# A change to a kernel

A Trainium2 kernel in raw Bass. Each change is traced through the code before it is run; then its result is given, and at the end why.

## The inputs

From the reference program:

~~~python
kernel_name = 'mk_perceiver_d2_seqx_r4_8350c2'
~~~

The reference program's inputs, by name, type and shape:

~~~text
x: float32 [32, 32, 256]
ctx_1024: float32 [32, 257, 256]
itok_BxS_8_8191: int32 [32, 32]
itok_BxS2_1_8191: int32 [32, 257]
mask_BxSxS2_if1: int32 [32, 32, 257]
L0_xattn_W_q: float32 [256, 256]
L0_xattn_W_k: float32 [256, 256]
L0_xattn_W_v: float32 [256, 256]
L0_xattn_W_o: float32 [256, 256]
L0_attn_w_qkv: float32 [256, 768]
L0_attn_b_qkv: float32 [768]
L0_attn_w_out: float32 [256, 256]
L0_attn_b_out: float32 [256]
L0_ffn_w_gate: float32 [768, 256]
L0_ffn_w_up: float32 [768, 256]
L0_ffn_w_down: float32 [256, 768]
L1_xattn_edge_index: int32 [2, 16]
L1_xattn_Wq: float32 [256, 256]
L1_xattn_bq: float32 [256]
L1_xattn_Wk: float32 [256, 256]
L1_xattn_bk: float32 [256]
L1_xattn_Wv: float32 [256, 256]
L1_xattn_bv: float32 [256]
L1_attn_lt_w_in: float32 [768, 256]
L1_attn_lt_b_in: float32 [768]
L1_attn_lt_w_out: float32 [256, 256]
L1_attn_lt_b_out: float32 [256]
L1_attn_st_w_in: float32 [768, 256]
L1_attn_st_b_in: float32 [768]
L1_attn_st_w_out: float32 [256, 256]
L1_attn_st_b_out: float32 [256]
L1_attn_protos: float32 [8, 256]
L1_attn_fus_w: float32 [256, 512]
L1_attn_fus_b: float32 [256]
L1_ffn_router_weight: float32 [256, 8]
L1_ffn_w1: float32 [8, 256, 704]
L1_ffn_w2: float32 [8, 352, 256]
~~~

## The kernel

This version passes the check below. Parts that the changes do not touch are left out, as marked.

~~~python
from contextlib import ExitStack
import math
import numpy as np
import concourse.bass as bass
from concourse import mybir
F32 = mybir.dt.float32
I32 = mybir.dt.int32
I16 = mybir.dt.int16
BF16 = mybir.dt.bfloat16
ALU = mybir.AluOpType
ACT = mybir.ActivationFunctionType
AX = mybir.AxisListType
# ... lines 13 to 41 left out
def at_least(eng, sem, value):
    if isinstance(value, int) and value <= 0:
        return
    eng.wait_ge(sem, value)
# ... lines 46 to 169 left out
class Consts:
    def __init__(self, cst):
# ... lines 172 to 174 left out
        self.row = cst[:, C_ROW:C_ROW + 4]
# ... lines 176 to 218 left out
def distance_attention(nc, a, sb_, sem, ratio_sem, psum, bank, c, cst, x, w, loaded, x_loaded, wn, late, early):
    with ExitStack() as own:
# ... lines 221 to 262 left out
        negm_ready, p_ready = sem("negm_ready"), sem("p_ready")
        pt_full, pt_done = sem("pt_full"), [sem("pt0_done"), sem("pt1_done")]
        pv_done, keys_read = sem("pv_done"), sem("keys_read")
        var_ready, rstd_ready, xn_ready = sem("var_ready"), sem("rstd_ready"), sem("xn_ready")
# ... lines 267 to 281 left out
        with nc.Block() as block:
# ... lines 283 to 307 left out
            def _(pool):
# ... lines 309 to 311 left out
                def root(t):
                    pool.wait_ge(var_ready, t + 1)
                    nc.gpsimd.tensor_tensor(rstd[:], veps[:], c.half[:, 0:1], ALU.pow).then_inc(rstd_ready, 1)
# ... lines 315 to 327 left out
                root(0)
# ... lines 329 to 331 left out
                for n in range(N):
                    t, b = n // BT, n % BT
                    if b == 0 and t + 1 < NT:
                        root(t + 1)
# ... lines 336 to 343 left out
                    if n in (FINAL, FINAL + 1):
                        ratio.root(pool, n - FINAL)
# ... lines 346 to 348 left out
            def _(act):
# ... lines 350 to 365 left out
                def exps(n, g):
# ... lines 367 to 374 left out
                    nc.scalar.activation(prob[n % 2][:, g, :], s_sb[n % 2][:, g, :], ACT.Exp,
                                         bias=negm[:, b, g:g + 1], accum_out=esum[t % 2][:, b, g:g + 1]) \
                        .then_inc(p_ready, 1)
# ... lines 378 to 408 left out
            def _(pe):
                pe.wait_ge(cst_loaded, 16)
                def turn_x(t):
                    pe.wait_ge(xn_ready, t + 1)
# ... lines 413 to 450 left out
                def turn_p(n):
                    for j in range(2):
                        pe.wait_ge(p_ready, 4 * n + 2 * j + 2)
# ... lines 454 to 552 left out
            def _(dve):
# ... lines 554 to 557 left out
                def norm(t):
                    dve.wait_ge(rstd_ready, t + 1)
                    at_least(dve, misc_full, uses["xT", t - 1] if t > 0 else 0)
                    nc.vector.tensor_scalar(xn[:], x[:, t, :], mv[:, 0:1], rstd[:], ALU.subtract, ALU.mult) \
                        .then_inc(xn_ready, 1)
# ... lines 563 to 570 left out
                def rows_max(n):
                    b = n % BT
                    dve.wait_ge(bias_ready, 4 * n + 4)
                    at_least(dve, p_ready, 4 * (n - 2) + 4)
# ... lines 575 to 592 left out
                def copy_turned(n):
# ... lines 594 to 598 left out
                    dve.wait_ge(p_ready, 4 * n + 4)
# ... lines 600 to 604 left out
                def denominators(t):
                    dve.wait_ge(p_ready, 4 * BT * (t + 1))
# ... lines 607 to 736 left out
    return lambda lo, m, b: xT[lo:lo + 64, m, SQ * b:SQ * b + SQ]
def heads_apart(bd):
    return lambda lo, m, b: bd[lo:lo + 64, m, b, :, :].rearrange("p h k -> p (h k)")
def in_banks(scores):
    return scores[:].rearrange("p (f n) k -> p f (n k)", f=2)
def weigh_values(nc, dst, pT, vbd, c):
    for i in range(NG):
        for pair in range(2):
            for two in range(2):
                rows, n = slice(64 * pair, 64 * pair + 64), 4 * i + 2 * two
                ins = nc.tensor.matmul(
                    dst[64 * two:64 * two + 64, pair, :].rearrange("p (b n) -> p b n", b=2)[:, :, 33 * i:33 * i + 33],
                    pT[rows, n:n + 2, :].rearrange("p h q -> p (h q)"),
                    vbd[rows, 2 * (2 * (i % 2) + i // 2) + two, :, :], start=(i == 0), stop=True,
                    skip_group_check=True)
    return ins
def turn_blocks(nc, pT, prob):
    return nc.vector.transpose(pT[:].rearrange("p n q -> p (n q)"), prob[:].rearrange("p n k -> p (n k)"))
def shares(src):
    return src[:].rearrange("p j (b n) -> p (j b) n", b=2)[:, :, 0:33 * NG].rearrange("p b (i n) -> p i b n", i=NG)
def own_heads(nc, o, src, rden):
    for h in range(4):
        own, at = slice(SQ * h, SQ * h + SQ), DH * (h % 2)
        ins = nc.vector.tensor_tensor(
            o[own, :].rearrange("p (b i d) -> p i b d", b=BT, i=NG),
            shares(src)[own, :, :, at:at + DH],
            rden[own, :].rearrange("p (i b) -> p i b", b=BT).unsqueeze(3).broadcast_to([SQ, NG, BT, DH]), ALU.mult)
    return ins
def to_features(nc, oT, o):
    return nc.vector.transpose(oT[:].rearrange("p j (b q) -> p b j q", b=BT),
                               o[:].rearrange("p (b j n) -> p b j n", b=BT, j=2))
def slots(eng, step, steps=None, per=None):
    for u in (-2, -1, 0):
        step(u)
    with eng.Fori(1, NT - 3) as u:
        if steps:
            steps.enter(u, 1, per)
        step(u)
        if steps:
            steps.leave(NT - 4)
    for u in range(NT - 3, NT + 1):
        step(u)
def there(u, count=NT):
    return not isinstance(u, int) or 0 <= u < count
class RatioAttention:
    def __init__(self, nc, sb, sem, psum, bank, c, x, w, loaded):
        xn, xT = [sb(f"xn{i}", [P, D]) for i in range(2)], [sb(f"xT{i}", [P, KT, P]) for i in range(3)]
        stat, mv = sb("stat", [P, 6]), [sb(f"mv{i}", [P, 2]) for i in range(2)]
        veps, rstd = [sb(f"veps{i}", [P, 1]) for i in range(2)], [sb(f"rstd{i}", [P, 1]) for i in range(2)]
        bq2, wide, row = sb("bq2", [P, KT]), sb("wide", [P, KT, P]), sb("row", [P, D])
        qm2T, q2T = [sb(f"qm2T{i}", [P, KT, P]) for i in range(2)], [sb(f"q2T{i}", [P, KT, P]) for i in range(2)]
        kT = sb("kT", [P, KT, P])
        kbd, k2bd = ([sb(f"{name}{i}", [P, KT, BT, 4, SQ]) for i in range(2)] for name in ("kbd", "k2bd"))
        v, vbd = sb("v", [P, D]), [sb(f"vbd{i}", [P, 2 * NG, 2, 33]) for i in range(2)]
        square, inverse, num, prob, pT = ([sb(f"{name}{i}", [P, NH, SQ]) for i in range(2)]
                                          for name in ("square", "inverse", "num", "prob", "pT"))
        mx, sums, rden = sb("mx", [P, NH]), sb("sums", [P, NG * BT]), sb("rden", [P, NG * BT])
        o_own, o, oT = sb("o_own", [P, D]), sb("o", [P, D]), [sb(f"oT{i}", [P, KT, P]) for i in range(2)]
        s_banks, x_bank, qk_bank, v_bank, o_banks, y_bank = psum[:, 0:2, :], *bank[4:7], psum[:, 2:4, :], bank[7]
        eps = sb("eps", [P, 1])
        st = Steps(sem("dve_steps"))
        consts_set, marked, row_full, row_ready = sem("consts_set"), sem("marked"), sem("row_full"), sem("row_ready")
        var_ready, rstd_ready, xn_ready = sem("var_ready"), sem("rstd_ready"), sem("xn_ready")
        xT_full, xT_done, qk_full, qk_done = sem("xT_full"), sem("xT_done"), sem("qk_full"), sem("qk_done")
        k_ready, kbd_ready, k2_ready = sem("k_ready"), sem("kbd_ready"), sem("k2_ready")
        v_full, v_done, vbd_ready = sem("v_full"), sem("v_done"), sem("vbd_ready")
        s_full, s_read, inverse_ready = sem("s_full"), sem("s_read"), sem("inverse_ready")
        den_ready, ratio_ready, masked_ready = sem("den_ready"), sem("ratio_ready"), sem("masked_ready")
        sub_ready, p_ready, pT_ready = sem("sub_ready"), sem("p_ready"), sem("pT_ready")
        o_full, o_read, o_ready, oT_ready = sem("o_full"), sem("o_read"), sem("o_ready"), sem("oT_ready")
        y_full, y_done, bias_added = sem("y_full"), sem("y_done"), sem("bias_added")
        flat = [P, NH, SQ]
        ones = lambda lo, m, b: c.ones[lo:lo + 64, :]
        heads = lambda lo, m, b: c.headq[lo:lo + 64, :]
        def root(pool, n):
            pool.wait_ge(var_ready, n + 1)
            nc.gpsimd.tensor_tensor(rstd[n % 2][:], veps[n % 2][:], c.half[:, 0:1], ALU.pow).then_inc(rstd_ready, 1)
        def pool_start(pool):
            pool.wait_ge(loaded["ratio"], 16 * len(GROUPS["ratio"]))
            for i in range(2):
# ... lines 817 to 824 stand in the diff
                spread_batches(nc.gpsimd, vbd[u % 2], v, c).then_inc(vbd_ready, 1)
            if there(u + 2):
                n = u + 2
                pool.wait_ge(k_ready, n + 1)
                at_least(pool, s_full, n - 1)
# ... lines 830 to 838 stand in the diff
                pool.wait_ge(inverse_ready, n + 1)
                at_least(pool, p_ready, n - 1)
                nc.gpsimd.tensor_tensor(num[n % 2][:], square[n % 2][:], inverse[n % 2][:], ALU.mult) \
                    .then_inc(ratio_ready, 1)
                pool.wait_ge(ratio_ready, n + 1)
# ... lines 844 to 849 stand in the diff
            nc.scalar.copy(sums[:].rearrange("p (i b) -> p i b", b=BT), shares(o_banks)[:, :, :, 32])
            for h in range(4):
                mine, at = slice(SQ * h, SQ * h + SQ), DH * (h % 2)
                ins = nc.scalar.copy(o_own[mine, :].rearrange("p (b i d) -> p i b d", b=BT, i=NG),
                                     shares(o_banks)[mine, :, :, at:at + DH])
            ins.then_inc(o_read, 1)
        def act_exp(act, u):
            act.wait_ge(sub_ready, u + 1)
            at_least(act, pT_ready, u - 1)
            nc.scalar.activation(prob[u % 2][:], num[u % 2][:], ACT.Exp).then_inc(p_ready, 1)
        def act_step(act, u):
            if there(u - 1):
                act_own(act, u - 1)
            if there(u + 3):
                n = u + 3
                act.wait_ge(xT_full, n + 1)
                at_least(act, v_full, n - 2)
                nc.scalar.copy(xT[n % 3][:], x_bank[:, 0:D].rearrange("p (k t) -> p k t", k=KT)) \
                    .then_inc(xT_done, 1)
            if there(u + 1):
                act.wait_ge(kbd_ready, u + 2)
                nc.scalar.activation(k2bd[(u + 1) % 2][:], kbd[(u + 1) % 2][:], ACT.Square).then_inc(k2_ready, 1)
            if there(u + 2):
                n = u + 2
                act.wait_ge(qk_full, n + 1)
                at_least(act, kbd_ready, n)
                for m in range(KT):
                    at = P * (KT + m)
                    ins = nc.scalar.activation(kT[:, m, :], qk_bank[:, at:at + P], ACT.Identity,
                                               bias=w["ra_bqk"][:, KT + m:KT + m + 1])
                ins.then_inc(k_ready, 1)
                at_least(act, s_full, n - 1)
                for m in range(KT):
                    at = P * m
                    nc.scalar.activation(q2T[n % 2][:, m, :], qk_bank[:, at:at + P], ACT.Square,
                                         bias=w["ra_bqk"][:, m:m + 1])
                    ins = nc.scalar.activation(qm2T[n % 2][:, m, :], qk_bank[:, at:at + P], ACT.Identity,
                                               bias=bq2[:, m:m + 1], scale=-2.0)
                ins.then_inc(qk_done, 1)
            if there(u):
                act_exp(act, u)
            if there(u + 1):
                n = u + 1
                act.wait_ge(s_full, n + 1)
                at_least(act, ratio_ready, n - 1)
                nc.scalar.activation(in_banks(inverse[n % 2]), s_banks[:, :, D:2 * D], ACT.Identity, bias=eps[:]) \
                    .then_inc(den_ready, 1)
                nc.scalar.activation(in_banks(square[n % 2]), s_banks[:, :, 0:D], ACT.Square, scale=0.5) \
                    .then_inc(s_read, 1)
                act.wait_ge(v_full, n + 1)
                at_least(act, vbd_ready, n)
                nc.scalar.copy(v[:], v_bank[:, 0:D]).then_inc(v_done, 1)
        def pe_start(pe):
            pe.wait_ge(loaded["ratio"], 16 * len(GROUPS["ratio"]))
            pe.wait_ge(consts_set, 1)
            for k in range(KT):
                ins = nc.tensor.matmul(qk_bank[:, 0:D], wide[:, k, :], w["ra_o"][:, k, :], start=(k == 0),
                                       stop=(k == KT - 1))
            ins.then_inc(row_full, 1)
        def pe_output(pe, n):
            pe.wait_ge(oT_ready, n + 1)
            at_least(pe, y_done, n)
            project_tokens(nc, y_bank, oT[n % 2], w["ra_o"]).then_inc(y_full, 1)
        def pe_values(pe, u):
            pe.wait_ge(pT_ready, u + 1)
            pe.wait_ge(vbd_ready, u + 1)
            at_least(pe, o_read, u)
            weigh_values(nc, o_banks, pT[u % 2], vbd[u % 2], c).then_inc(o_full, 1)
        def pe_step(pe, u):
            if there(u + 3):
                n = u + 3
                pe.wait_ge(xn_ready, n + 1)
                at_least(pe, xT_done, n)
                turn_tokens(nc, x_bank, xn[n % 2], c).then_inc(xT_full, 1)
            if there(u + 2):
                n = u + 2
                pe.wait_ge(xT_done, n + 1)
                pe.wait_ge(row_ready, 1)
                at_least(pe, qk_done, n)
                project_qk(nc, qk_bank, w["ra_qkv"], xT[n % 3]).then_inc(qk_full, 1)
# ... lines 930 to 945 left out
        def norm_stats(dve, n):
            i = n % 2
            st.link(dve, nc.vector.bn_stats(stat[:], x[:, n, :]))
            at_least(dve, xn_ready, n - 1)
            st.link(dve, nc.vector.bn_aggr(mv[i][:], stat[:]))
            nc.vector.tensor_scalar(veps[i][:], mv[i][:, 1:2], LN_EPS, None, ALU.add).then_inc(var_ready, 1)
        def norm_apply(dve, n):
# ... lines 953 to 955 left out
            nc.vector.tensor_scalar(xn[i][:], x[:, n, :], mv[i][:, 0:1], rstd[i][:], ALU.subtract, ALU.mult) \
                .then_inc(xn_ready, 1)
# ... lines 958 to 980 left out
        def dve_row(dve):
            dve.wait_ge(row_full, 1)
            nc.vector.tensor_tensor(row[:], qk_bank[:, 0:D], w["ra_bo"][:], ALU.add).then_inc(row_ready, 1)
        def dve_output(dve, n):
            dve.wait_ge(y_full, n + 1)
            dve.wait_ge(bias_added, n + 1)
            nc.vector.tensor_tensor(x[:, n, :], y_bank[:, 0:D], x[:, n, :], ALU.add).then_inc(y_done, 1)
        def dve_step(dve, u):
# ... lines 989 to 998 left out
            if there(u):
                dve.wait_ge(p_ready, u + 1)
# ... lines 1001 to 1006 left out
        self.root, self.norm_stats, self.norm_apply = root, norm_stats, norm_apply
# ... lines 1008 to 1013 left out
def quantised_ffn(nc, a, sb_, sem, bank, c, x, w, loaded, wn, cx, ratio, shared, segment):
# ... lines 1015 to 1043 left out
    x_normed, x_1, xn_ready, xT_full, xT_done = (fsem("x_normed"), fsem("x_1"), fsem("xn_ready"), fsem("xT_full"),
# ... lines 1045 to 1067 left out
    with nc.Block() as block:
# ... lines 1069 to 1155 left out
        def _(pe):
# ... lines 1157 to 1185 left out
            for i in range(NT // 2):
                pe.wait_ge(xn_ready, i + 1)
# ... lines 1188 to 1212 left out
            pe.wait_ge(segment.row_ready, 1)
# ... lines 1214 to 1233 left out
        def _(dve):
# ... lines 1235 to 1287 left out
            for i in range(NT // 2):
                dve.wait_ge(x_1, i + 1)
                piece = xn[:, 2 * i:2 * i + 2, :]
                nc.vector.tensor_scalar(piece, piece, ROUND, scale[:, X:X + 1], ALU.subtract, ALU.mult) \
                    .then_inc(xn_ready, 1)
# ... lines 1293 to 1388 left out
class ContextAttention:
    def __init__(self, nc, a, sb, sem, bank, c, x, w, loaded, cx, far_from):
# ... lines 1391 to 1410 left out
        var_ready, rstd_ready, xn_ready = sem("var_ready"), sem("rstd_ready"), sem("xn_ready")
# ... lines 1412 to 1415 left out
        bias_added = sem("bias_added")
# ... lines 1417 to 1430 left out
        def pool_step(pool, u):
# ... lines 1432 to 1436 left out
            if there(u + 3):
                n = u + 3
                pool.wait_ge(xn_ready, n + 1)
                nc.gpsimd.tensor_tensor(x[:, n, :], x[:, n, :], w["cx_bv"][:], ALU.add).then_inc(bias_added, 1)
# ... lines 1441 to 1494 left out
        def pe_step(pe, u):
            if there(u + 3):
                n = u + 3
                pe.wait_ge(xn_ready, n + 1)
# ... lines 1499 to 1550 left out
        def norm_stats(dve, n):
            i = n % 2
            st.link(dve, nc.vector.bn_stats(stat[:], x[:, n, :]))
            at_least(dve, xn_ready, n - 1)
            st.link(dve, nc.vector.bn_aggr(mv[i][:], stat[:]))
            nc.vector.tensor_scalar(veps[i][:], mv[i][:, 1:2], LN_EPS, None, ALU.add).then_inc(var_ready, 1)
        def norm_apply(dve, n):
# ... lines 1558 to 1560 left out
            nc.vector.tensor_scalar(xn[i][:], x[:, n, :], mv[i][:, 0:1], rstd[i][:], ALU.subtract, ALU.mult) \
                .then_inc(xn_ready, 1)
# ... lines 1563 to 1572 left out
        def dve_step(dve, u):
# ... lines 1574 to 1582 left out
            if there(u - 1):
                n = u - 1
                dve.wait_ge(y_full, n + 1)
                dve.wait_ge(bias_added, n + 1)
# ... lines 1587 to 1603 left out
class SegmentAttention:
    def __init__(self, nc, in_wn, in_shared, sem, psum, bank, c, x, w, loaded):
        row, fold = in_wn.take([P, D]), in_wn.take([P, KT, D])
# ... lines 1607 to 1637 left out
        var_ready, rstd_ready, xn_ready = sem("var_ready"), sem("rstd_ready"), sem("xn_ready")
        consts_set, marked = sem("consts_set"), sem("marked")
        fold_full, fold_done, row_full, row_ready = sem("fold_full"), sem("fold_done"), sem("row_full"), sem("row_ready")
# ... lines 1641 to 1646 left out
        p_ready, pT_ready = sem("p_ready"), sem("pT_ready")
        o_full, o_read, o_ready, oT_ready = sem("o_full"), sem("o_read"), sem("o_ready"), sem("oT_ready")
        bias_added = sem("bias_added")
# ... lines 1650 to 1664 left out
        def root(pool, t):
            pool.wait_ge(var_ready, t + 1)
            nc.gpsimd.tensor_tensor(rstd[t % 2][:], veps[t % 2][:], c.half[:, 0:1], ALU.pow) \
                .then_inc(rstd_ready, 1)
        def pool_start(pool):
            root(pool, 0)
            root(pool, 1)
# ... lines 1672 to 1676 left out
        def pool_step(pool, u):
            t, s = u // 2, u % 2
            if s == 0 and there(t + 3) and t + 3 >= 2:
                root(pool, t + 3)
# ... lines 1681 to 1686 left out
            if s == 1 and there(t + 1):
                pool.wait_ge(xn_ready, t + 2)
                pool.wait_ge(row_ready, 1)
                nc.gpsimd.tensor_tensor(x[:, t + 1, :], x[:, t + 1, :], row[:], ALU.add) \
                    .then_inc(bias_added, 1)
# ... lines 1692 to 1708 left out
        def act_exp(act, n):
            act.wait_ge(sub_ready, n + 1)
            at_least(act, pT_ready, n - 1)
            nc.scalar.activation(prob[n % 2][:], score[n % 2][:], ACT.Exp).then_inc(p_ready, 1)
# ... lines 1713 to 1773 left out
        def pe_step(pe, u):
            t, s = u // 2, u % 2
            if s == 1 and there(t + 2):
                n = t + 2
                pe.wait_ge(xn_ready, n + 1)
# ... lines 1779 to 1846 left out
        def norm_stats(dve, t):
            i = t % 2
            st.link(dve, nc.vector.bn_stats(stat[:], x[:, t, :]))
            at_least(dve, xn_ready, t - 1)
            st.link(dve, nc.vector.bn_aggr(mv[i][:], stat[:]))
            nc.vector.tensor_scalar(veps[i][:], mv[i][:, 1:2], LN_EPS, None, ALU.add).then_inc(var_ready, 1)
        def norm_apply(dve, t):
# ... lines 1854 to 1856 left out
            nc.vector.tensor_scalar(xn[i][:], x[:, t, :], mv[i][:, 0:1], rstd[i][:], ALU.subtract, ALU.mult) \
                .then_inc(xn_ready, 1)
# ... lines 1859 to 1880 left out
        def off_maximum(dve, n):
# ... lines 1882 to 1888 left out
            at_least(dve, p_ready, n - 1)
# ... lines 1890 to 1905 left out
        def turn(dve, n):
            dve.wait_ge(p_ready, n + 1)
# ... lines 1908 to 1913 left out
        def add(dve, t):
            dve.wait_ge(f_full, f_use["fused", t])
            dve.wait_ge(bias_added, t + 1)
# ... lines 1917 to 1923 left out
        def dve_row(dve):
            dve.wait_ge(row_full, 1)
            st.done(nc.vector.tensor_tensor(row[:], row_bank[:, 0:D], w["fus_b"][:], ALU.add))
            st.link(dve, nc.vector.tensor_tensor(column[:], row_bank[:, D:D + KT], w["st_bo"][:], ALU.add))
            dve.sem_inc(row_ready, 1)
        def dve_step(dve, u):
# ... lines 1930 to 1942 left out
            if s == 1 and there(t + 1):
# ... lines 1944 to 1950 left out
                st.link(dve, nc.vector.tensor_tensor(
                    others[n % 2][:], same[:].unsqueeze(1).broadcast_to([P, BT, SQ]),
                    c.row.unsqueeze(2).broadcast_to([P, BT, SQ]), ALU.mult))
# ... lines 1954 to 1961 left out
        self.fold_done, self.row_ready, self.s_full = fold_done, row_ready, s_full
        self.features, self.off_maximum, self.dve_turn, self.short, self.add = features, off_maximum, turn, short, add
# ... lines 1964 to 2001 left out
def experts(nc, a, sb_, region, sem, bank, c, x, w, loaded, segment, ex, given_back, out):
    if True:
# ... lines 2004 to 2032 left out
        last, after = sb("last", [P, NE]), sb("after", [P, MB, NE])
# ... lines 2034 to 2047 left out
        veps_ready, rstd_ready, xn_ready = esem("veps_ready"), esem("rstd_ready"), esem("xn_ready")
# ... lines 2049 to 2060 left out
        with nc.Block() as block:
            @block.sync
            def _(sp):
# ... lines 2064 to 2071 left out
                sp.wait_ge(xn_ready, NT - 2)
                sp.dma_start(of_rows[:, early, 0:D], xn[:, early, :]).then_inc(rows_kept, 16)
                last_tiles = slice(NT - 2, NT)
                sp.wait_ge(xn_ready, NT)
# ... lines 2076 to 2080 left out
            def _(pool):
                pool.wait_ge(given_back, 2)
                def root(n):
                    pool.wait_ge(veps_ready, n + 1)
                    nc.gpsimd.tensor_tensor(rstd[:, n:n + 1], veps[:, n:n + 1], c.half[:, 0:1], ALU.pow) \
                        .then_inc(rstd_ready, 1)
                nc.gpsimd.memset(o[0][:], 0.0).then_inc(zeros_set, 1)
                for u in range(MERGE, TAIL + 1):
                    if u >= MERGE + 2:
                        root(u - MERGE - 2)
# ... lines 2091 to 2107 left out
                for n in range(TAIL + 1 - MERGE - 2, NT):
                    root(n)
# ... lines 2110 to 2180 left out
            def _(pe):
                pe.wait_ge(given_back, 2)
                pe.wait_ge(loaded["router"], 16)
                def turn_x(n, first, count):
                    pe.wait_ge(xn_ready, first + count)
# ... lines 2186 to 2290 left out
            def _(dve):
# ... lines 2292 to 2299 left out
                def norm_apply(t):
                    dve.wait_ge(rstd_ready, t + 1)
                    nc.vector.tensor_scalar(xn[:, t, :], x[:, t, :], mv[:, t, 0:1], rstd[:, t:t + 1],
                                            ALU.subtract, ALU.mult).then_inc(xn_ready, 1)
# ... lines 2304 to 2531 left out
~~~

## The check

Each version is built for the chip and then run in the instruction-level simulator with its race detector on. The run must end, and the outputs must be finite and agree with the reference within bounds. A version can fail by a data race, a semaphore race, a deadlock, NaN or inf, wrong values, a read of memory that it has not written, or a refusal by the build. The simulator fills memory that was never written with NaN and refuses most reads of bytes that still belong to an earlier tile.

## Change 1, to the kernel above

~~~diff
--- before.py
+++ after.py
@@ -817,8 +817,12 @@
                 mark_batches(nc.gpsimd, vbd[i], c).then_inc(marked, 1)
             pool.wait_ge(marked, 2)
         def pool_step(pool, u):
-            if there(u + 4):
-                root(pool, u + 4)
+            if there(u + 2):
+                n = u + 2
+                pool.wait_ge(xn_ready, n + 1)
+                pool.wait_ge(row_ready, 1)
+                at_least(pool, p_ready, u + 1)
+                nc.gpsimd.tensor_tensor(x[:, n, :], x[:, n, :], row[:], ALU.add).then_inc(bias_added, 1)
             if there(u):
                 pool.wait_ge(v_done, u + 1)
                 at_least(pool, o_full, u - 1)
@@ -830,9 +834,6 @@
                 for m in range(KT):
                     ins = spread_heads(nc.gpsimd, kbd[n % 2][:, m, :, :, :], kT[:, m, :], c.head)
                 ins.then_inc(kbd_ready, 1)
-                pool.wait_ge(xn_ready, n + 1)
-                pool.wait_ge(row_ready, 1)
-                nc.gpsimd.tensor_tensor(x[:, n, :], x[:, n, :], row[:], ALU.add).then_inc(bias_added, 1)
             if there(u + 1):
                 n = u + 1
                 pool.wait_ge(s_read, n + 1)
@@ -844,6 +845,8 @@
                 nc.gpsimd.tensor_tensor(num[n % 2][:], num[n % 2][:],
                                         c.causal.unsqueeze(1).broadcast_to([P, NH, SQ]), ALU.add) \
                     .then_inc(masked_ready, 1)
+            if there(u + 5):
+                root(pool, u + 5)
         def act_own(act, n):
             act.wait_ge(o_full, n + 1)
             at_least(act, o_ready, n)
~~~

### Trace

1. The diff, in order.
 - Hunk 1, `pool_step` head: `root(pool, u + 4)` goes. The bias add on `x[:, u+2, :]` comes in, with waits on `xn_ready`, `row_ready` and a new one on `p_ready`.
 - Hunk 2: the old bias add and its two waits leave the place after `kbd_ready`.
 - Hunk 3: `root(pool, u + 5)`, guarded by `there(u + 5)`, comes in after `masked_ready`. It touches `veps`, `rstd`, `var_ready` and `rstd_ready`.

2. The moved add. Could it write `x[:, n, :]` while VectorE still reads it? The readers are `bn_stats(stat[:], x[:, n, :])` and `norm_apply`, the latter ending in `.then_inc(xn_ready, 1)`. The wait `pool.wait_ge(xn_ready, n + 1)` moves with the add. `row[:]` is guarded by `row_ready`. The later writer, `dve_output`, waits `bias_added, n + 1`. All operands are SBUF tensors, so GpSimd may use them. This closes.

3. Does the new `at_least(pool, p_ready, u + 1)` form a cycle? At u = -2 and -1 the values are -1 and 0, so there is no wait. At u = 0 Pool wants 1, from `act_exp(0)`.
 - That needs `sub_ready` 1, which needs num[0] masked. Pool does this in its n = u+1 block at u = -1, one step earlier.
 - Ahead of the exp, ACT step 0 waits for `xT_full` 4, `v_full` of at least 1, `kbd_ready` 2, `qk_full` 3 and an `s_full` of at least 1. `kbd_ready` 2 comes from Pool step -1. `qk_full` 3 needs `xT_done` 3 from ACT step -1.
 - At u = 5, `p_ready` 6 needs masked num[5] from Pool step 4, and `act_own(4)` needs `vbd_ready` 5, also from Pool step 4.
 - At the last add, u = NT-3, `p_ready` NT-2 follows the same pattern.
 The printed part gives no cycle through this wait.

4. The moved root. The end of step u directly precedes the start of step u+1, and u+5 equals (u+1)+4. So from the second step on, the root sequence stands in its old place. Only the first step can differ.

5. Who does which root? The attention before this one runs `if n in (FINAL, FINAL + 1): ratio.root(pool, n - FINAL)`, giving roots 0 and 1. `slots` begins with `for u in (-2, -1, 0)`. The old first step, u = -2, did `root(2)`, completing 0, 1, 2, and u = -1 did `root(3)`. The new first step does `root(3)` at its end, and u = -1 does `root(4)`. The driver call is left out, but a first step of -3 would have made the old code repeat `root(1)`, so -2 is the start that fits.

6. Does anything else supply root(2)? The `pool_start` lines printed wait for `loaded["ratio"]`, call `mark_batches` twice and wait `marked`. None is a root, and the diff adds none. So `rstd_ready` receives one increment fewer than there are tiles: NT-1 for roots 0, 1, 3, …, NT-1.

7. What does VectorE do at tile 2? The printed uses pair `norm_apply(n)` with `rstd_ready`; its wait lines, 953-955, are left out, while the sibling `norm` has `dve.wait_ge(rstd_ready, t + 1)`. So tile 2 wants the value 3, and after roots 0 and 1 it is 2. Pool's `root(3)` waits `var_ready` 4, raised by `norm_stats(3)`.
 - If `norm_apply(2)` is before `norm_stats(3)` on VectorE, VectorE waits for `rstd_ready` 3 and Pool for `var_ready` 4. Neither moves.
 - If `norm_stats(3)` is first, its wait is `xn_ready` at 2, already met. Then `root(3)` lifts `rstd_ready` to 3 while writing rstd[1], and `norm_apply(2)` would use rstd[0] left by tile 0, a wrong scale. Each later apply is released by the next tile's root. The last apply, n = NT-1, wants NT increments and only NT-1 exist, so it never starts.

8. Could the shifted release race first? `root(n+2)` overwrites rstd[n%2] only after `var_ready` n+3. `norm_stats(n+2)` raises that after waiting `xn_ready` n+1, hence after `norm_apply(n)`. Before it writes `veps` for n+3, `norm_stats` waits `xn_ready` n+2. That needs `rstd_ready` n+2, now `root(n+2)`, later than the read by `root(n+1)`. Both pairs stay ordered.

9. Weighing. The moved add and the `p_ready` wait hold on the printed lines. Dropping tile 2's root is certain, and both VectorE orders end with an apply starved of an increment. Wrong scales may arise on the way, but the run would not end to be compared. The forecast is a hang.

Verdict before the run: it deadlocks (chance of passing: 4 in 100).

### Result

The version deadlocked.

~~~text
DeadlockException: Deadlock detected!
simulate(): machine quiescent with 8 timeline(s) still parked — deadlock:
  Core 0: PL waits for DVE, DVE waits for PL.
  Core 0: PL is stuck at I-636 (TensorTensor, kernel.py:813): ra_var_ready (Sem161) is 3 and must be >= 4. DVE I-5327 (TensorScalarPtr, kernel.py:954) would add 1, but comes 22 instructions after I-5289, where DVE is stuck; 4 more instructions would add to it.
  Core 0: DVE is stuck at I-5289 (EventSemaphore, just before kernel.py:959): ra_rstd_ready (Sem162) is 2 and must be >= 3. PL I-636 (TensorTensor, kernel.py:813) would add 1, but PL is stuck at it; 4 more instructions would add to it.
  Core 0: SP is stuck at I-5499 (EventSemaphore, just after kernel.py:295): barrier_Pool_Activation_PE_DVE_SP_release (Sem97) is 0 and must be >= 1. PL I-5502 (EventSemaphore, just before kernel.py:140) would add 4, but comes 78 instructions after I-636, where PL is stuck; 5 more instructions would add to it.
  Core 0: ACT is stuck at I-1423 (TensorCopy, kernel.py:870): ra_xT_full (Sem164) is 2 and must be >= 3. PE I-3308 (Matmult, kernel.py:705) would add 1, but comes 17 instructions after I-3287, where PE is stuck; 5 more instructions would add to it.
  Core 0: PE is stuck at I-3287 (EventSemaphore, just before kernel.py:471): pt0_done (Sem144) is 31 and must be >= 32. DVE I-5293 (TensorCopy, kernel.py:596) would add 1, but comes 3 instructions after I-5289, where DVE is stuck.
~~~

## Trying a fix

Steps 6 and 7 name it: no step does `root(2)`. Pool, in `root(3)`, sees `ra_var_ready` 3 and needs 4; VectorE sees `ra_rstd_ready` 2 and needs 3. The first step, u = -2, must supply tile 2's root at its head, where it stood before.

~~~diff
--- before.py
+++ after.py
@@ -818,4 +818,6 @@
             pool.wait_ge(marked, 2)
         def pool_step(pool, u):
+            if isinstance(u, int) and u == -2:
+                root(pool, 2)
             if there(u + 2):
                 n = u + 2
~~~

Pool now issues roots 2, 3, 4 and so on in the old order, one per tile, so VectorE's apply of tile 2 gets `rstd_ready` 3 and can go on to raise `var_ready` 4. The moved add and the `u + 5` root stay. The risk left is the untested `p_ready` wait against unprinted VectorE or TensorE orders; the printed producers all stand in earlier Pool steps, so passing is likely. Chance of passing: 88 in 100.

The patched version passed the check.

The run confirms that with `root(pool, 2)` back at the head of step -2 the waits resolve; the patched version was not run on a chip. The patch cures the fault. Only that first root gives up the move to the tail. The moved add and the `p_ready` wait were run only together, so the pass does not test either one alone. "the printed producers all stand in earlier Pool steps" is false for `p_ready`: `act_exp(act, u)` on ScalarE raises it in its own step u.

## Why change 1 failed

A wait for a count needs a producer for each increment up to it. Before the change, the preceding attention issued roots 0 and 1 and the head of step -2 issued root 2, so the sequence had no gap. Raising the index to `u + 5` in the same first step opens one. A chip would be harmed too (not run): the waits are unsatisfiable from the code's own counts, and the Trainium skill's page on debugging hangs names an unsatisfiable set of semaphore waits as a usual cause of a hang.

The trace in hindsight. The cause was reached as it happened. Steps 4 to 6 decided it. Step 7 gave two VectorE orders because the wait lines of `norm_apply` and the lines that call `norm_stats` and `norm_apply` are left out; the message settles it for the first branch, `norm_apply(2)` before `norm_stats(3)`. Step 5 inferred the first step u = -2 from left-out driver code; the patched version, keyed on `u == -2`, supports it. The doubt about the `p_ready` wait in step 3 is settled for the simulator, since the patched version keeps that wait and the moved add.

To carry over. When a software-pipelined call is moved from the head of a step to the tail with its index raised by one, list the indices issued by the prologue and the first step: if the head of the very first step issued an index, that index loses its producer unless it is issued separately.
